# A change to a kernel

A Trainium2 kernel in Tile for eight cores. Each change is traced through the code before it is run; then its result is given, and at the end why.

## The inputs

From the reference program:

~~~python
kernel_name = 'mk_cond_resid_d2_seqx_r2_4241dc'
~~~

The reference program's inputs, by name, type and shape, before any split over the cores:

~~~text
x: bfloat16 [64, 128, 512]
cond_2048: bfloat16 [64, 1024]
L0_cond_W_in: bfloat16 [2048, 512]
L0_cond_W_conv: bfloat16 [1024, 1, 4]
L0_cond_b_conv: bfloat16 [1024]
L0_cond_ln_g: bfloat16 [1024]
L0_cond_ln_b: bfloat16 [1024]
L0_cond_W_xproj: bfloat16 [48, 1024]
L0_cond_W_dt: bfloat16 [16, 16]
L0_cond_b_dt: bfloat16 [16]
L0_cond_A_log: bfloat16 [16]
L0_cond_D: bfloat16 [1024]
L0_cond_W_out: bfloat16 [512, 1024]
L1_cond_q_weight: bfloat16 [512, 512]
L1_cond_k_weight: bfloat16 [512, 512]
L1_cond_v_weight: bfloat16 [512, 512]
L1_cond_w_weight: bfloat16 [512, 512]
L1_cond_u_weight: bfloat16 [512, 512]
~~~

## The kernel

This version passes the check below.

~~~python
import numpy as np
import ml_dtypes
import concourse.bass as bass
from concourse import mybir, dve_ops
BF = mybir.dt.bfloat16
F32 = mybir.dt.float32
AF = mybir.ActivationFunctionType
ALU = mybir.AluOpType
AX = mybir.AxisListType
NB, T, DM, DI, DS = 8, 128, 512, 1024, 16
NT = 8
NH = 16
def input_shard_spec():
    c = ("core_a", "core_b", "hbm")
    return {"x": (c, None, None), "cond_2048": (c, None)}
def _consts():
    p = np.arange(128)
    cols = {}
    cols["ident"] = np.eye(128)
    cols["mb"] = (p[:, None] % 8 == np.arange(8)[None]).astype(np.float32)
    cols["mt"] = (p[:, None] // 8 == np.arange(16)[None]).astype(np.float32)
    cols["gm"] = (p[:, None] // 16 == np.arange(8)[None]).astype(np.float32)
    cols["od"] = (p[:, None] % 16 == np.arange(16)[None]).astype(np.float32)
    sel = np.zeros((128, 128))
    sel[:8] = (np.arange(8)[:, None] == p[None] % 8)
    cols["sel"] = sel
    oh = np.zeros((128, 128))
    oh[:16] = (np.arange(16)[:, None] == p[None] % 16)
    cols["ohT"] = oh
    e = np.zeros((128, 4, 128))
    for ob in range(4):
        e[p % 32 == ob, ob, :] = 1
    cols["eh"] = e.reshape(128, 512)
    cols["ones"] = np.ones((128, 128))
    off, arrs, o = {}, [], 0
    for k, a in cols.items():
        off[k] = (o, o + a.shape[1])
        o += a.shape[1]
        arrs.append(a)
    return np.concatenate(arrs, 1).astype(ml_dtypes.bfloat16), off
def kernel(tc, ins, outs):
    from contextlib import ExitStack
    nc = tc.nc
    out = outs[0]
    x, cond = ins["x"], ins["cond_2048"]
    W = {k[3:]: v for k, v in ins.items() if k.startswith("L")}
    V, S, G, PE = nc.vector, nc.scalar, nc.gpsimd, nc.tensor
    es = ExitStack()
    with es:
        cp = es.enter_context(tc.sbuf_pool(name="cp", bufs=1))
        sp = es.enter_context(tc.sbuf_pool(name="sp", bufs=2))
        s1 = es.enter_context(tc.sbuf_pool(name="s1", bufs=1))
        sg3 = es.enter_context(tc.sbuf_pool(name="sg3", bufs=3))
        pu = es.enter_context(tc.psum_pool(name="pu", bufs=2))
        py = es.enter_context(tc.psum_pool(name="py", bufs=1))
        pw = es.enter_context(tc.psum_pool(name="pw", bufs=2))
        dp = es.enter_context(tc.tile_pool(name="dp", bufs=1, space=bass.MemoryType.DRAM))
        def PW():
            return pw.tile([128, 512], F32, name="w")
        carr, off = _consts()
        ct = cp.tile([128, carr.shape[1]], BF, name="ct")
        C = {k: ct[:, a:b] for k, (a, b) in off.items()}
        ident, mb, mt, gm, od = C["ident"], C["mb"], C["mt"], C["gm"], C["od"]
        sel, ohT, ones = C["sel"][0:8, :], C["ohT"][0:16, :], C["ones"]
        xrow = [None] * NT
        def load_x(i):
            xrow[i] = sg3.tile([128, 512], BF, name="xrow", bufs=4)
            nc.sync.dma_start(xrow[i][:], x[:, 16 * i:16 * i + 16, :].rearrange("b t m -> t b m"))
        winT = cp.tile([128, 4, 2 * DI], BF, name="winT")
        win = W["cond_W_in"]
        wxT = cp.tile([128, 8, 48], BF, name="wxT")
        condt = cp.tile([8, 1024], BF, name="condt")
        wcv = cp.tile([128, 8, 4], BF, name="wcv")
        lng = cp.tile([128, 8], BF, name="lng")
        lnb = cp.tile([128, 8], BF, name="lnb")
        gb2 = cp.tile([2, 1024], BF, name="gb2")
        bcv = cp.tile([1, 1024], BF, name="bcv")
        ab = cp.tile([16, 2], BF, name="ab")
        wxd = cp.tile([16, 1024], BF, name="wxd")
        wdtT = cp.tile([16, 16], BF, name="wdtT")
        Drep = cp.tile([128, 1024], BF, name="Drep")
        load_x(0)
        def win_t(h):
            nc.sync.dma_start_transpose(winT[:, :, h * 512:(h + 1) * 512], win[h * 512:(h + 1) * 512, :])
        win_t(0)
        win_t(1)
        nc.sync.dma_start_transpose(wxT[:], W["cond_W_xproj"][:, :])
        win_t(2)
        win_t(3)
        with nc.allow_non_contiguous_dma(reason="small vectors"):
            S.dma_start(ct[:], nc.inline_tensor(carr, name="kconst")[:, :])
            G.dma_start(wcv[:], W["cond_W_conv"].rearrange("(a p) o k -> p a (o k)", p=128))
            S.dma_start(condt[:], cond[:, :])
            G.dma_start(lng[:], W["cond_ln_g"].rearrange("(a p) -> p a", p=128))
            S.dma_start(bcv[:], W["cond_b_conv"].rearrange("(a p) -> a p", a=1))
            G.dma_start(lnb[:], W["cond_ln_b"].rearrange("(a p) -> p a", p=128))
            S.dma_start(wxd[:], W["cond_W_xproj"][32:48, :])
            G.dma_start(wdtT[:], W["cond_W_dt"].rearrange("e f -> f e"))
            G.dma_start(ab[:, 0:1], W["cond_A_log"].rearrange("(p a) -> p a", a=1))
            G.dma_start(ab[:, 1:2], W["cond_b_dt"].rearrange("(p a) -> p a", a=1))
            G.dma_start(gb2[0:1, :], W["cond_ln_g"].rearrange("(a p) -> a p", a=1))
            G.dma_start(gb2[1:2, :], W["cond_ln_b"].rearrange("(a p) -> a p", a=1))
            G.dma_start(Drep[:], W["cond_D"].rearrange("(a p) -> a p", a=1).broadcast_to([128, 1024]))
        load_x(1)
        zer = cp.tile([128, 16], F32, name="zer")
        V.memset(zer[:], 0.0)
        onep = cp.tile([128, 1], F32, name="onep")
        V.memset(onep[:], 1.0)
        g0 = sg3.tile([128, 1024], F32, name="g")
        V.memset(g0[:], 0.0)
        nhalf = cp.tile([128, 1], F32, name="nhalf")
        phalf = cp.tile([128, 1], F32, name="phalf")
        V.memset(nhalf[:], -0.5)
        V.memset(phalf[:], 0.5)
        dcv = cp.tile([128, 4, 8, 128], BF, name="dcv")
        dg = cp.tile([128, 8, 128], BF, name="dg")
        idb = ident.unsqueeze(1).to_broadcast([128, 8, 128])
        R = cp.tile([128, 8, 51], BF, name="R")
        Rr = cp.tile([128, 8, 100], BF, name="Rr")
        SR = cp.tile([128, 100], F32, name="SR")
        a01 = cp.tile([128, 1], F32, name="a01")
        bdt = cp.tile([128, 1], F32, name="bdt")
        bc = lambda ap, n: ap.unsqueeze(2).to_broadcast([128, 8, n])
        def setup_conv():
            for k in range(4):
                V.tensor_tensor(dcv[:, k, :, :], idb, wcv[:, :, k:k + 1].to_broadcast([128, 8, 128]), ALU.mult)
        def setup_stats():
            pd = PW()
            for a in range(8):
                PE.matmul(pd[:, a * 16:(a + 1) * 16], wxd[:, a * 128:(a + 1) * 128], wdtT[:], start=True, stop=True)
            wxc = cp.tile([128, 8, 48], BF, name="wxc")
            V.tensor_copy(wxc[:, :, 0:32], wxT[:, :, 0:32])
            V.tensor_copy(wxc[:, :, 32:48], pd[:, 0:128].rearrange("p (a e) -> p a e", a=8))
            V.tensor_tensor(Rr[:, :, 0:48], wxc[:], bc(lng[:], 48), ALU.mult)
            V.tensor_tensor(Rr[:, :, 51:99], wxc[:], bc(lnb[:], 48), ALU.mult)
            V.memset(Rr[:, :, 48:49], -1.0 / 1024)
            V.tensor_tensor(Rr[:, :, 49:50], bc(lng[:], 1), bc(lng[:], 1), ALU.mult)
            V.tensor_tensor(Rr[:, :, 50:51], bc(lng[:], 1), bc(lnb[:], 1), ALU.mult)
            V.tensor_tensor(Rr[:, :, 99:100], bc(lnb[:], 1), bc(lnb[:], 1), ALU.mult)
            pr = PW()
            for a in range(8):
                PE.matmul(pr[:, 0:100], ones, Rr[:, a, :], start=a == 0, stop=a == 7)
            V.tensor_copy(SR[:], pr[:, 0:100])
            SRm = cp.tile([128, 51], F32, name="SRm")
            V.tensor_scalar(SRm[:], SR[:, 0:51], -1.0 / 1024, None, ALU.mult)
            V.memset(SRm[:, 48:49], 0.0)
            V.tensor_tensor(R[:], Rr[:, :, 0:51], SRm[:].unsqueeze(1).to_broadcast([128, 8, 51]), ALU.add)
            V.tensor_scalar(R[:, :, 49:51], R[:, :, 49:51], 2.0, None, ALU.mult)
            pa = PW()
            PE.matmul(pa[:, 0:2], ohT, ab[:], start=True, stop=True)
            V.tensor_copy(bdt[:], pa[:, 1:2])
            S.activation(a01[:], pa[:, 0:1], AF.Tanh)
            V.tensor_scalar(a01[:], a01[:], -0.01, None, ALU.mult)
            V.tensor_tensor(dg[:], idb, lng[:].unsqueeze(2).to_broadcast([128, 8, 128]), ALU.mult)
        xrp = [None]
        st8 = [dict() for _ in range(NT)]
        Pprev = [onep[:, 0:1]]
        def gen_xT(i):
            d = st8[i]
            pt = pw.tile([128, 1024], BF, name="w")
            for k in range(4):
                PE.transpose(pt[:, k * 128:(k + 1) * 128], xrow[i][:, k * 128:(k + 1) * 128], ident)
            xTi = sp.tile([128, 4, 128], BF, name="xTi")
            S.copy(xTi[:], pt[:, 0:512].rearrange("p (k t) -> p k t", k=4))
            d["xTi"] = xTi
        def gen_A1(i):
            d = st8[i]
            E = V if i == 0 else G
            gen_xT(i)
            xr = sp.tile([128, 8, 152], BF, name="xr")
            if i == 0:
                G.memset(xr[:, :, 0:24], 0.0)
            else:
                G.tensor_copy(xr[:, :, 0:24], xrp[0][:, :, 128:152])
            xrp[0] = xr
            yield 240, 1, False
            xTi = d["xTi"]
            for hf in range(2):
                p = PW()
                for q in range(4):
                    a = hf * 4 + q
                    o = p[:, q * 128:(q + 1) * 128]
                    for k in range(4):
                        PE.matmul(o, winT[:, k, a * 128:(a + 1) * 128], xTi[:, k, :], start=k == 0, stop=False)
                    PE.matmul(o, condt[:, a * 128:(a + 1) * 128], sel, start=False, stop=True)
                    if q == 1:
                        yield 560, 0, True
                S.copy(xr[:, hf * 4:hf * 4 + 4, 24:152], p[:].rearrange("p (q t) -> p q t", q=4))
                yield 560, hf, False
            xc = sp.tile([128, 8, 128], BF, name="xc")
            sq = s1.tile([128, 8, 128], BF, name="sq")
            for hf in range(2):
                p = PW()
                for q in range(4):
                    a = hf * 4 + q
                    o = p[:, q * 128:(q + 1) * 128]
                    for k in range(4):
                        s0 = 24 - 8 * (3 - k)
                        PE.matmul(o, dcv[:, k, a, :], xr[:, a, s0:s0 + 128], start=k == 0, stop=False)
                    PE.matmul(o, bcv[:, a * 128:(a + 1) * 128], C["ones"][0:1, :], start=False, stop=True)
                    if q == 1:
                        yield 560, 0, True
                hs = slice(hf * 4, hf * 4 + 4)
                S.activation(xc[:, hs, :], p[:].rearrange("p (q t) -> p q t", q=4), AF.Silu)
                if i == 0:
                    V.tensor_tensor(sq[:, hs, :], xc[:, hs, :], xc[:, hs, :], ALU.mult)
                else:
                    S.activation(sq[:, hs, :], xc[:, hs, :], AF.Square)
                yield 560, 2 * hf, False
            ps = PW()
            for a in range(8):
                PE.matmul(ps[:, 0:51], xc[:, a, :], R[:, a, :], start=a == 0, stop=a == 7)
            for a in range(8):
                PE.matmul(ps[:, 64:66], sq[:, a, :], Rr[:, a, 48:50], start=a == 0, stop=a == 7)
            s = sp.tile([128, 66], F32, name="s")
            S.copy(s[:, 0:51], ps[:, 0:51])
            S.copy(s[:, 64:66], ps[:, 64:66])
            d.update(xc=xc, s=s)
            yield 450, 1, False
        def gen_gate(i):
            d = st8[i]
            gt = sp.tile([128, 8, 128], BF, name="gt")
            xTi = d["xTi"]
            for hf in range(2):
                p = PW()
                for q in range(4):
                    a = 8 + hf * 4 + q
                    for k in range(4):
                        PE.matmul(p[:, q * 128:(q + 1) * 128], winT[:, k, a * 128:(a + 1) * 128], xTi[:, k, :],
                                  start=k == 0, stop=k == 3)
                    if q == 1:
                        yield 450, 0, True
                S.activation(gt[:, hf * 4:hf * 4 + 4, :], p[:].rearrange("p (q t) -> p q t", q=4), AF.Silu)
                yield 450, 0, False
            d["gt"] = gt
        def gen_A2(i):
            d = st8[i]
            E = V if i == 0 else G
            xc, s = d["xc"], d["s"]
            w = sp.tile([128, 64], F32, name="wk")
            cc = iter(range(64))
            col = lambda: (lambda c: w[:, c:c + 1])(next(cc))
            nm = s[:, 48:49]
            v1, v2, rstd, std, a_, na, t_, n1, nrm = [col() for _ in range(9)]
            E.tensor_scalar(v1, nm, nm, s[:, 64:65], ALU.mult, ALU.add)
            E.tensor_scalar(v2, v1, -1.0, 0.0, ALU.mult, ALU.max)
            E.tensor_scalar(v2, v2, 1e-5, 0.0, ALU.add, ALU.add)
            G.tensor_tensor(rstd, v2, nhalf[:], ALU.pow)
            bcd = sp.tile([128, 48], F32, name="bcd")
            E.tensor_scalar(bcd[:], s[:, 0:48], rstd, 0.0, ALU.mult, ALU.add)
            E.tensor_tensor(bcd[:], bcd[:], SR[:, 51:99], ALU.add)
            vc = sp.tile([128, 2, 8, 16], BF, name="vc")
            for q, c0 in ((0, 32), (1, 16)):
                E.tensor_tensor(vc[:, q, :, :], bcd[:, c0:c0 + 16].unsqueeze(1).to_broadcast([128, 8, 16]),
                                mb.unsqueeze(2).to_broadcast([128, 8, 16]), ALU.mult)
            E.tensor_tensor(std, v2, rstd, ALU.mult)
            ms = sp.tile([128, 2], BF, name="ms")
            E.tensor_copy(ms[:, 0:1], nm)
            E.tensor_copy(ms[:, 1:2], std)
            yield 0, 3, False
            pc = PW()
            for q in range(2):
                PE.matmul(pc[:, q * 16:(q + 1) * 16], vc[:, q, :, :].rearrange("p b d -> p (b d)"), mt, start=True, stop=True)
            ad = sp.tile([128, 16], F32, name="ad")
            cT = sp.tile([128, 16], F32, name="cT")
            S.activation(ad[:], pc[:, 0:16], AF.Tanh, bias=bdt[:, 0:1])
            E.tensor_scalar(ad[:], ad[:], a01[:, 0:1], 1.0, ALU.mult, ALU.add)
            S.copy(cT[:], pc[:, 16:32])
            pm = pw.tile([128, 1024], BF, name="w")
            PE.transpose(pm[0:2, 0:128], ms[:], ident)
            msT = sp.tile([2, 128], BF, name="msT")
            S.copy(msT[:], pm[0:2, 0:128])
            E.tensor_scalar(a_, SR[:, 49:50], nm, s[:, 49:50], ALU.mult, ALU.subtract)
            E.tensor_scalar(na, a_, nm, s[:, 65:66], ALU.mult, ALU.subtract)
            E.tensor_scalar(t_, na, rstd, s[:, 50:51], ALU.mult, ALU.subtract)
            E.tensor_scalar(n1, t_, rstd, SR[:, 99:100], ALU.mult, ALU.subtract)
            E.tensor_scalar(n1, n1, -1.0, 0.0, ALU.mult, ALU.max)
            E.tensor_scalar(n1, n1, 1.0, 0.0, ALU.min, ALU.add)
            G.tensor_tensor(nrm, n1, phalf[:], ALU.pow)
            E.tensor_scalar(bcd[:, 0:16], bcd[:, 0:16], nrm, rstd, ALU.mult, ALU.mult)
            yield 120, 1, False
            P = sp.tile([128, 16], F32, name="P")
            V.tensor_tensor_scan(P[:], ad[:], zer[:], Pprev[0], ALU.mult, ALU.add)
            Pprev[0] = P[:, 15:16]
            iP = sp.tile([128, 16], F32, name="iP")
            V.reciprocal(iP[:], P[:])
            w2 = sp.tile([128, 16, 8], BF, name="w2")
            E.tensor_tensor(w2[:], iP[:].unsqueeze(2).to_broadcast([128, 16, 8]),
                            gm.unsqueeze(1).to_broadcast([128, 16, 8]), ALU.mult)
            yield 0, 0, False
            xn = sp.tile([128, 1024], BF, name="xn")
            for hf in range(2):
                p = PW()
                for q in range(4):
                    a = hf * 4 + q
                    o = p[:, q * 128:(q + 1) * 128]
                    PE.matmul(o, xc[:, a, :], dg[:, a, :], start=True, stop=False)
                    PE.matmul(o, msT[:], gb2[:, a * 128:(a + 1) * 128], start=False, stop=True)
                S.copy(xn[:, hf * 512:(hf + 1) * 512], p[:])
                yield 460, hf, False
            pi = PW()
            PE.matmul(pi[:, 0:16], w2[:].rearrange("p t b -> p (t b)"), od, start=True, stop=True)
            bdp = sp.tile([128, 16], F32, name="bdp")
            S.copy(bdp[:], pi[:, 0:16])
            E.tensor_tensor(bdp[:], bdp[:], bcd[:, 0:16], ALU.mult)
            vu = sp.tile([128, 8, 16], BF, name="vu")
            E.tensor_tensor(vu[:], bdp[:].unsqueeze(1).to_broadcast([128, 8, 16]),
                            mb.unsqueeze(2).to_broadcast([128, 8, 16]), ALU.mult)
            ub = sp.tile([128, 16, 128], BF, name="ub")
            hi = sp.tile([128, 16], F32, name="hi")
            lo = sp.tile([128, 16], F32, name="lo")
            cb = sp.tile([128, 16, 8], BF, name="cb")
            for q in range(4):
                E.tensor_tensor(ub[:, 4 * q:4 * q + 4, :],
                                vu[:].rearrange("p b d -> p (b d)").unsqueeze(1).to_broadcast([128, 4, 128]),
                                mt[:, 4 * q:4 * q + 4].unsqueeze(2).to_broadcast([128, 4, 128]), ALU.mult)
                if q == 0:
                    G.tensor_scalar(hi[:], iP[:], 10.0, 0.0, ALU.mult, ALU.add)
                    G.tensor_scalar(lo[:], iP[:], -10.0, 0.0, ALU.mult, ALU.add)
                    G.tensor_tensor(cT[:], cT[:], P[:], ALU.mult)
                    G.tensor_tensor(cb[:], cT[:].unsqueeze(2).to_broadcast([128, 16, 8]),
                                    gm.unsqueeze(1).to_broadcast([128, 16, 8]), ALU.mult)
            yield 30, 0, False
            xnD = s1.tile([128, 1024], BF, name="xnD")
            dr = sp.tile([128, 128], BF, name="dr")
            S.activation(dr[:], ident, AF.Copy, scale=rstd)
            d.update(ub=ub, hi=hi, lo=lo, cb=cb, xn=xn, xnD=xnD, dr=dr)
        gcur = [g0]
        us = {}
        def emit_u(i, t):
            if t >= 16:
                i, t = i + 1, t - 16
            if i >= NT:
                return
            d = st8[i]
            u = pu.tile([128, 1024], F32, name="u")
            for hf in range(2):
                PE.matmul(u[:, hf * 512:(hf + 1) * 512], d["ub"][:, t, :], d["xn"][:, hf * 512:(hf + 1) * 512],
                          start=True, stop=True)
            us[(i, t)] = u
        def emit_y(i, t, g):
            d = st8[i]
            if t == 0:
                d["y"] = py.tile([128, 8, 128], F32, name="y")
            y = d["y"]
            gv = g[:].bitcast(BF).rearrange("p (j two) -> p j two", two=2)
            for a in range(8):
                PE.matmul(y[:, a, 8 * t:8 * t + 8], gv[:, a * 128:(a + 1) * 128, 1], d["cb"][:, t, :],
                          start=t == 0 and a % 4 == 0, stop=False, skip_group_check=True)
        def emit_D(i):
            d = st8[i]
            for a in range(8):
                PE.matmul(d["y"][:, a, :], d["xnD"][:, a * 128:(a + 1) * 128], d["dr"][:], start=False, stop=True,
                          skip_group_check=True)
        def emit_yg(i):
            d = st8[i]
            yg = s1.tile([128, 8, 128], BF, name="yg")
            V.tensor_tensor(yg[:], d["y"][:], d["gt"][:], ALU.mult)
            d["yg"] = yg
        class Fill:
            def __init__(self):
                self.gens, self.held, self.now = [], None, 0
            def add(self, g):
                self.gens.append([g, self.now])
            def _run(self, e):
                try:
                    cost, delay, hold = next(e[0])
                except StopIteration:
                    if e in self.gens:
                        self.gens.remove(e)
                    self.held = None
                    return 0
                e[1] = self.now + delay
                self.held = e if hold else None
                return cost
            def step(self, budget):
                while budget > 0:
                    e = self.held
                    if e is None:
                        ready = [g for g in self.gens if g[1] <= self.now]
                        if not ready:
                            break
                        e = ready[0]
                    budget -= self._run(e)
                self.now += 1
            def finish(self, g):
                while any(e[0] is g for e in self.gens):
                    e = self.held or [e for e in self.gens if e[0] is g][0]
                    self._run(e)
            def drain(self):
                while self.gens:
                    self._run(self.held or self.gens[0])
        F = Fill()
        woT = cp.tile([128, 8, 512], BF, name="woT")
        lw = {n: cp.tile([128, 4, 512], BF, name=f"l{n}T") for n in "qkvuw"}
        s1rep = cp.tile([128, 512], BF, name="s1rep")
        qkdc = cp.tile([128, 4, 8], F32, name="qkdc")
        vrep = cp.tile([128, 512], BF, name="vrep")
        udw = cp.tile([128, 512], BF, name="udw")
        winv = cp.tile([128, 512], BF, name="winv")
        wdr = cp.tile([128, 8, 512], BF, name="wdr")
        wd_d = dp.tile([8, 512], BF, name="wd_d")
        def load_L1():
            nc.sync.dma_start_transpose(woT[:], W["cond_W_out"][:, :])
            for n in "qkvuw":
                nc.sync.dma_start_transpose(lw[n][:], W[f"cond_{n}_weight"][:, :])
        def gen_L1():
            pt = pw.tile([128, 1024], BF, name="w")
            for a in range(8):
                PE.transpose(pt[:, a * 8:(a + 1) * 8], condt[:, a * 128:(a + 1) * 128], ident[0:8, 0:8])
            cT2 = cp.tile([128, 8, 8], BF, name="cT2")
            S.activation(cT2[:], pt[:, 0:64].rearrange("p (a b) -> p a b", a=8), AF.Square)
            srep = cp.tile([128, 8, 16, 8], BF, name="srep")
            for a in range(8):
                G.tensor_copy(srep[:, a, :, :], cT2[:, a, :].unsqueeze(1).to_broadcast([128, 16, 8]))
            yield 300, 0, False
            s2rep = s1.tile([128, 512], BF, name="s2rep", tag="jk")
            for q, dst in ((0, s1rep), (1, s2rep)):
                p = PW()
                PE.matmul(p[:], sel, condt[:, q * 512:(q + 1) * 512], start=True, stop=True)
                S.copy(dst[:], p[:])
                yield 220, 0, False
            rq = cp.tile([128, 64], F32, name="rq")
            for j, n in enumerate("qk"):
                w2 = sp.tile([128, 4, 512], BF, name="wsq", tag="big")
                for h in range(2):
                    S.activation(w2[:, 2 * h:2 * h + 2, :], lw[n][:, 2 * h:2 * h + 2, :], AF.Square)
                yield 0, 2, False
                pq = PW()
                for o in range(4):
                    for k in range(4):
                        PE.matmul(pq[:, o * 8:o * 8 + 8], w2[:, k, o * 128:(o + 1) * 128], cT2[:, k, :], start=k == 0, stop=k == 3)
                V.tensor_scalar(rq[:, j * 32:j * 32 + 32], pq[:, 0:32], 1e-8, None, ALU.add)
                yield 400, 0, False
            G.tensor_tensor(rq[:, 0:32], rq[:, 0:32], rq[:, 32:64], ALU.mult)
            rt = {}
            for n in "vuw":
                w2 = sp.tile([128, 4, 512], BF, name="wsq", tag="big")
                for h in range(2):
                    S.activation(w2[:, 2 * h:2 * h + 2, :], lw[n][:, 2 * h:2 * h + 2, :], AF.Square)
                yield 0, 2, False
                a0 = 0 if n == "v" else 4
                p = PW()
                for k in range(4):
                    PE.matmul(p[:], srep[:, a0 + k, :, :].rearrange("p t b -> p (t b)"), w2[:, k, :], start=k == 0, stop=k == 3)
                    if k == 1:
                        yield 430, 0, True
                rt[n] = (s1 if n == "w" else sp).tile([128, 512], F32, name="rt" + n, tag="sk2" if n == "w" else "xs")
                V.tensor_scalar(rt[n][:], p[:], 1e-8, None, ALU.add)
                yield 430, 0, False
            yield 0, 1, False
            S.activation(rq[:, 0:32], rq[:, 0:32], AF.Sqrt)
            for n in "vuw":
                S.activation(rt[n][:], rt[n][:], AF.Sqrt)
            yield 0, 3, False
            V.reciprocal(rq[:, 0:32], rq[:, 0:32])
            G.tensor_scalar(qkdc[:].rearrange("p o b -> p (o b)"), rq[:, 0:32], 32.0 ** -0.5, 0.0, ALU.mult, ALU.add)
            G.tensor_copy(winv[:], rt["w"][:])
            V.reciprocal(rt["v"][:], rt["v"][:])
            G.tensor_tensor(vrep[:], rt["v"][:], s2rep[:], ALU.mult)
            yield 0, 1, False
            V.reciprocal(rt["u"][:], rt["u"][:])
            G.tensor_tensor(udw[:], rt["u"][:], rt["w"][:], ALU.mult)
            yield 0, 1, False
            wdb = cp.tile([8, 512], BF, name="wdb")
            with nc.allow_low_precision(reason="bf16 scale"):
                V.reciprocal(wdb[:], rt["w"][0:8, :])
            nc.sync.dma_start(wd_d[:], wdb[:])
            nc.sync.dma_start(wdr[:].rearrange("p b o -> p (b o)"),
                              wd_d[:].rearrange("b o -> (b o)").unsqueeze(0).broadcast_to([128, 4096]))
            yield 0, 0, False
        qT = cp.tile([128, 4, NB, T], BF, name="qT")
        kT = cp.tile([128, 4, NB, T], BF, name="kT")
        vbm = cp.tile([128, NB, 512], BF, name="vbm")
        bbm = cp.tile([128, NB, 512], BF, name="bbm")
        v_d = dp.tile([T, NB, 512], BF, name="v_d")
        b_d = dp.tile([T, NB, 512], BF, name="b_d")
        def gen_E(i):
            d = st8[i]
            last = i == NT - 1
            E = V if last else G
            p = PW()
            PE.matmul(p[:], ident, xrow[i][:], start=True, stop=False)
            for a in range(8):
                PE.matmul(p[:], d["yg"][:, a, :], woT[:, a, :], start=False, stop=a == 7)
                if a in (2, 5):
                    yield 700, 0, True
            x1 = sp.tile([128, 512], BF, name="x1")
            S.copy(x1[:], p[:])
            xs = sp.tile([128, 512], F32, name="xs")
            E.tensor_tensor(xs[:], x1[:], s1rep[:], ALU.mult)
            yield 430, 2, False
            w = sp.tile([128, 8], F32, name="wk2")
            jk = s1.tile([128, 512], BF, name="jk")
            nm, e2, v1, rs, nb = [w[:, c:c + 1] for c in range(5)]
            S.activation(jk[:], xs[:], AF.Copy, scale=-1.0 / 512, accum_out=nm)
            S.activation(jk[:], xs[:], AF.Square, scale=512.0 ** -0.5, accum_out=e2)
            E.tensor_scalar(v1, nm, nm, e2, ALU.mult, ALU.subtract)
            E.tensor_scalar(v1, v1, -1.0, 0.0, ALU.mult, ALU.max)
            E.tensor_scalar(v1, v1, 1e-5, 0.0, ALU.add, ALU.add)
            G.tensor_tensor(rs, v1, nhalf[:], ALU.pow)
            E.tensor_tensor(nb, nm, rs, ALU.mult)
            yield 0, 3, False
            xl = s1.tile([128, 512], BF, name="xl")
            S.activation(xl[:], xs[:], AF.Identity, bias=nb, scale=rs)
            yield 0, 1, False
            pt = pw.tile([128, 1024], BF, name="w")
            for k in range(4):
                PE.transpose(pt[:, k * 128:(k + 1) * 128], xl[:, k * 128:(k + 1) * 128], ident)
            xlT = sp.tile([128, 4, 128], BF, name="xlT")
            S.copy(xlT[:], pt[:, 0:512].rearrange("p (k t) -> p k t", k=4))
            yield 230, 1, False
            tb = slice(16 * i, 16 * i + 16)
            for n, dst in (("q", qT), ("k", kT)):
                p = PW()
                for o in range(4):
                    for k in range(4):
                        PE.matmul(p[:, o * 128:(o + 1) * 128], lw[n][:, k, o * 128:(o + 1) * 128], xlT[:, k, :],
                                  start=k == 0, stop=k == 3)
                    if o == 1:
                        yield 450, 0, True
                for o in range(4):
                    dv = dst[:, o, :, tb].rearrange("p b t -> p t b")
                    sv = p[:, o * 128:(o + 1) * 128].rearrange("p (t b) -> p t b", b=8)
                    if n == "q":
                        V.tensor_tensor(dv, sv, qkdc[:, o, :].unsqueeze(1).to_broadcast([128, 16, 8]), ALU.mult)
                    else:
                        S.copy(dv, sv)
                yield 450, 0, False
            p = PW()
            for k in range(4):
                PE.matmul(p[:], xlT[:, k, :], lw["v"][:, k, :], start=k == 0, stop=k == 3)
                if k == 1:
                    yield 430, 0, True
            vs = sp.tile([128, 512], BF, name="vs")
            V.tensor_tensor(vs[:], p[:], vrep[:], ALU.mult)
            nc.sync.dma_start(v_d[tb, :, :].rearrange("t b o -> (t b) o"), vs[:])
            nc.sync.dma_start(vbm[tb, :, :], v_d[tb, :, :])
            yield 430, 1, False
            pt = pw.tile([128, 1024], BF, name="w")
            for k in range(4):
                PE.transpose(pt[:, k * 128:(k + 1) * 128], vs[:, k * 128:(k + 1) * 128], ident)
            vT = sp.tile([128, 4, 128], BF, name="vT")
            S.copy(vT[:], pt[:, 0:512].rearrange("p (k t) -> p k t", k=4))
            yield 230, 1, False
            p = PW()
            for k in range(4):
                PE.matmul(p[:], vT[:, k, :], lw["u"][:, k, :], start=k == 0, stop=k == 3)
                if k == 1:
                    yield 430, 0, True
            sk = s1.tile([128, 512], BF, name="sk")
            S.copy(sk[:], p[:])
            bs = sp.tile([128, 512], BF, name="bs")
            sk2 = s1.tile([128, 512], F32, name="sk2")
            xw = s1.tile([128, 512], F32, name="xw")
            G.tensor_tensor(xw[:], x1[:], winv[:], ALU.mult)
            E.tensor_tensor(sk2[:], sk[:], udw[:], ALU.mult)
            E.tensor_tensor(bs[:], sk2[:], xw[:], ALU.add)
            nc.sync.dma_start(b_d[tb, :, :].rearrange("t b o -> (t b) o"), bs[:])
            nc.sync.dma_start(bbm[tb, :, :], b_d[tb, :, :])
            yield 430, 0, False
        mpad = [cp.tile([128, 4, 32], BF, name=f"mpad{j}") for j in range(2)]
        at_st = [dict() for _ in range(NB)]
        def attn_S(b):
            mp = mpad[b % 2]
            for r2 in range(2):
                p = pu.tile([128, 2, 4, 128], F32, name="u")
                for o in range(4):
                    for rr in range(2):
                        r = r2 * 2 + rr
                        PE.matmul(p[:, rr, o, :], qT[32 * r:32 * r + 32, o, b, :], kT[32 * r:32 * r + 32, o, b, :],
                                  start=True, stop=True)
                V.tensor_reduce(mp[:, 2 * r2:2 * r2 + 2, 0:4], p[:], AX.X, ALU.max, negate=True)
        def attn_mT(b):
            pt = pw.tile([128, 1024], BF, name="w")
            PE.transpose(pt[:, 0:128], mpad[b % 2][:].rearrange("p r c -> p (r c)"), ident)
            mT = sp.tile([128, 128], BF, name="mT")
            S.copy(mT[:], pt[:, 0:128])
            at_st[b]["mT"] = mT
        def attn_T(b):
            mT = at_st[b]["mT"]
            PT = sp.tile([128, 4, 4, 128], BF, name="PT", tag="big")
            for r2 in range(2):
                p = pu.tile([128, 2, 4, 128], F32, name="u")
                for o in range(4):
                    for z in range(2):
                        for rr in range(2):
                            r = r2 * 2 + rr
                            rs = slice(32 * r, 32 * r + 32)
                            if z == 0:
                                PE.matmul(p[:, rr, o, :], kT[rs, o, b, :], qT[rs, o, b, :], start=True, stop=False)
                            else:
                                PE.matmul(p[:, rr, o, :], C["eh"][rs, o * 128:(o + 1) * 128], mT[rs, :], start=False, stop=True)
                S.activation(PT[:, 2 * r2:2 * r2 + 2, :, :], p[:], AF.Exp)
            at_st[b]["PT"] = PT
        def attn_V(b):
            PT = at_st[b]["PT"]
            pv = py.tile([128, 8, 128], F32, name="y")
            pvv = pv[:].rearrange("p a t -> p (a t)")
            for h in range(NH):
                o, r = h // 4, h % 4
                PE.matmul(pvv[:, h * 32:(h + 1) * 32], PT[:, r, o, :], vbm[:, b, h * 32:(h + 1) * 32], start=True, stop=True)
                PE.matmul(pvv[:, 512 + h:513 + h], PT[:, r, o, :], ones[:, 0:1], start=True, stop=True)
            rc = sp.tile([128, 16], F32, name="rc")
            V.reciprocal(rc[:], pvv[:, 512:528])
            at = sp.tile([128, 16, 32], BF, name="at", tag="vs")
            V.tensor_tensor(at[:], pvv[:, 0:512].rearrange("p (h d) -> p h d", h=16),
                            rc[:].unsqueeze(2).to_broadcast([128, 16, 32]), ALU.mult)
            at_st[b]["at"] = at
        def attn_aT(b):
            pt = pw.tile([128, 1024], BF, name="w")
            atf = at_st[b]["at"][:].rearrange("p h d -> p (h d)")
            for k in range(4):
                PE.transpose(pt[:, k * 128:(k + 1) * 128], atf[:, k * 128:(k + 1) * 128], ident)
            aT = sp.tile([128, 4, 128], BF, name="aT", tag="vT")
            S.copy(aT[:], pt[:, 0:512].rearrange("p (k t) -> p k t", k=4))
            at_st[b]["aT"] = aT
        def attn_W(b):
            aT = at_st[b]["aT"]
            p = PW()
            PE.matmul(p[:], ident, bbm[:, b, :], start=True, stop=False)
            for k in range(4):
                PE.matmul(p[:], aT[:, k, :], lw["w"][:, k, :], start=False, stop=k == 3)
            fin = sp.tile([128, 512], BF, name="fin", tag="bs")
            V.tensor_tensor(fin[:], p[:], wdr[:, b, :], ALU.mult)
            at_st[b]["fin"] = fin
        def run_all(g):
            for _ in g:
                pass
        ENG = mybir.EngineType
        with tc.manual_schedule(engines={ENG.PE, ENG.DVE, ENG.Activation, ENG.Pool}):
            setup_conv()
            gA = gen_A1(0)
            next(gA)
            next(gA)
            next(gA)
            next(gA)
            next(gA)
            setup_stats()
            run_all(gA)
            run_all(gen_A2(0))
            load_L1()
            G.memset(mpad[0][:], 0.0)
            G.memset(mpad[1][:], 0.0)
            emit_u(0, 0)
            emit_u(0, 1)
            a1n = gen_A1(1)
            g_gate0 = gen_gate(0)
            F.add(g_gate0)
            F.add(a1n)
            a2n = None
            for i in range(NT):
                d = st8[i]
                G.tensor_tensor(d["xnD"][:], d["xn"][:], Drep[:], ALU.mult)
                if i + 2 < NT:
                    load_x(i + 2)
                if i > 0 and i + 1 < NT:
                    a2n = gen_A2(i + 1)
                    F.add(a2n)
                if i > 0:
                    F.add(gen_gate(i))
                late = None
                for t in range(16):
                    g = sg3.tile([128, 1024], F32, name="g")
                    V.custom_op(dve_ops.TENSOR_ADD_SAT, out=g[:], in0=gcur[0][:], in1=us[(i, t)][:],
                                s0=d["hi"][:, t:t + 1], s1=d["lo"][:, t:t + 1])
                    gcur[0] = g
                    if t == 0 and i > 0:
                        emit_yg(i - 1)
                        F.add(gen_E(i - 1))
                    if t == 1 and i > 0 and i + 2 < NT:
                        F.add(gen_A1(i + 2))
                    if i == 0 and t == 2:
                        F.add(gen_L1())
                    if i == 0 and t == 8:
                        F.finish(a1n)
                        a2n = gen_A2(1)
                        F.gens.insert(0, [a2n, F.now])
                        F.add(gen_A1(2))
                    if t == 14 and i + 1 < NT:
                        F.finish(a2n)
                    emit_u(i, t + 2)
                    if t == 0:
                        late = g
                        F.step(700)
                        continue
                    if t == 1:
                        emit_y(i, 0, late)
                    emit_y(i, t, g)
                    F.step(400 if t == 1 else 800)
                F.drain()
                emit_D(i)
            emit_yg(NT - 1)
            run_all(gen_E(NT - 1))
        ev2 = cp.tile([128, 2, 8, 512], BF, name="ev2", tag="winT")
        every = [cp.tile([128, 8, 512], BF, name=f"every{q}", tag=t)[:] for q, t in enumerate(("dcv", "woT"))]
        every += [ev2[:, 0], ev2[:, 1]]
        NQ = len(every)
        groups = [list(range(8))]
        ov = out.rearrange("(r b) t o -> b t r o", b=8)
        def gather(b):
            ev = every[b % NQ]
            with tc.collective(replica_groups=groups, shared_outs=[ev], sems=1) as cc:
                (recv,) = cc.sems
                n = cc.remote_dma_broadcast_einops(ev, at_st[b]["fin"][:], remote_sem=recv, repeat="R p f -> S p R f")
                cc.wait_inc(recv, n, acquire=[ev])
            nc.sync.dma_start(ov[b], ev)
        with tc.manual_schedule(engines={ENG.PE, ENG.DVE, ENG.Activation}):
            for b in range(NB + 3):
                if b < NB:
                    attn_S(b)
                if 0 <= b - 3:
                    attn_aT(b - 3)
                if 0 <= b - 2 < NB:
                    attn_V(b - 2)
                if 0 <= b - 1 < NB:
                    attn_T(b - 1)
                if 0 <= b - 3:
                    attn_W(b - 3)
                if b < NB:
                    attn_mT(b)
                if 0 <= b - 3:
                    gather(b - 3)
~~~

## The check

Each version is built for the chip and then run in the instruction-level simulator with its race detector on. The run must end, and the outputs must be finite and agree with the reference within bounds. A version can fail by a data race, a semaphore race, a deadlock, NaN or inf, wrong values, a read of memory that it has not written, or a refusal by the build. The simulator fills memory that was never written with NaN and refuses most reads of bytes that still belong to an earlier tile. Tile gives a tile its slot at its first write; tiles of one tag take their slots in the order in which the code first writes them, while other ready work may be reordered; a deadlock over slots is found when the kernel is built.

## Change 1, to the kernel above

~~~diff
--- before.py
+++ after.py
@@ -24,6 +24,13 @@
     sel = np.zeros((128, 128))
     sel[:8] = (np.arange(8)[:, None] == p[None] % 8)
     cols["sel"] = sel
+    tb = np.zeros((128, 2, 128))
+    for g in range(4):
+        for b in range(8):
+            tb[32 * g + b] = (p % 8 == b) & ((g == 0) | (p // 8 == g - 1))
+    tb[8] = 1
+    tb[32:, 1] = 0
+    cols["tb"] = tb.reshape(128, 256)
     oh = np.zeros((128, 128))
     oh[:16] = (np.arange(16)[:, None] == p[None] % 16)
     cols["ohT"] = oh
@@ -63,9 +70,13 @@
         ident, mb, mt, gm, od = C["ident"], C["mb"], C["mt"], C["gm"], C["od"]
         sel, ohT, ones = C["sel"][0:8, :], C["ohT"][0:16, :], C["ones"]
         xrow = [None] * NT
+        st8 = [dict() for _ in range(NT)]
         def load_x(i):
             xrow[i] = sg3.tile([128, 512], BF, name="xrow", bufs=4)
             nc.sync.dma_start(xrow[i][:], x[:, 16 * i:16 * i + 16, :].rearrange("b t m -> t b m"))
+            if i > 0:
+                st8[i]["xTi"] = sp.tile([128, 4, 128], BF, name="xTi")
+                nc.sync.dma_start_transpose(st8[i]["xTi"][:], xrow[i][:])
         winT = cp.tile([128, 4, 2 * DI], BF, name="winT")
         win = W["cond_W_in"]
         wxT = cp.tile([128, 8, 48], BF, name="wxT")
@@ -74,7 +85,7 @@
         lng = cp.tile([128, 8], BF, name="lng")
         lnb = cp.tile([128, 8], BF, name="lnb")
         gb2 = cp.tile([2, 1024], BF, name="gb2")
-        bcv = cp.tile([1, 1024], BF, name="bcv")
+        bcv = cp.tile([128, 8], BF, name="bcv")
         ab = cp.tile([16, 2], BF, name="ab")
         wxd = cp.tile([16, 1024], BF, name="wxd")
         wdtT = cp.tile([16, 16], BF, name="wdtT")
@@ -92,7 +103,7 @@
             G.dma_start(wcv[:], W["cond_W_conv"].rearrange("(a p) o k -> p a (o k)", p=128))
             S.dma_start(condt[:], cond[:, :])
             G.dma_start(lng[:], W["cond_ln_g"].rearrange("(a p) -> p a", p=128))
-            S.dma_start(bcv[:], W["cond_b_conv"].rearrange("(a p) -> a p", a=1))
+            S.dma_start(bcv[:], W["cond_b_conv"].rearrange("(a p) -> p a", p=128))
             G.dma_start(lnb[:], W["cond_ln_b"].rearrange("(a p) -> p a", p=128))
             S.dma_start(wxd[:], W["cond_W_xproj"][32:48, :])
             G.dma_start(wdtT[:], W["cond_W_dt"].rearrange("e f -> f e"))
@@ -121,6 +132,27 @@
         a01 = cp.tile([128, 1], F32, name="a01")
         bdt = cp.tile([128, 1], F32, name="bdt")
         bc = lambda ap, n: ap.unsqueeze(2).to_broadcast([128, 8, n])
+        tb2 = cp.tile([128, 1024], BF, name="tb2")
+        tembT = cp.tile([128, 8, 8], BF, name="tembT")
+        def setup_bias():
+            pt = pw.tile([128, 1024], BF, name="w")
+            for a in range(8):
+                PE.transpose(pt[:, a * 8:(a + 1) * 8], condt[:, a * 128:(a + 1) * 128], ident[0:8, 0:8])
+            V.tensor_copy(tembT[:], pt[:, 0:64].rearrange("p (a b) -> p a b", a=8))
+            cs = cp.tile([128, 8, 4], F32, name="cs")
+            V.tensor_scalar(cs[:, :, 3:4], wcv[:, :, 0:1], -1.0, None, ALU.mult)
+            V.tensor_tensor(cs[:, :, 2:3], cs[:, :, 3:4], wcv[:, :, 1:2], ALU.subtract)
+            V.tensor_tensor(cs[:, :, 1:2], cs[:, :, 2:3], wcv[:, :, 2:3], ALU.subtract)
+            V.tensor_tensor(cs[:, :, 0:1], wcv[:, :, 3:4], cs[:, :, 1:2], ALU.subtract)
+            tbT = cp.tile([128, 8, 4, 32], BF, name="tbT")
+            V.memset(tbT[:], 0.0)
+            V.tensor_tensor(tbT[:, :, :, 0:8], tembT[:].unsqueeze(2).to_broadcast([128, 8, 4, 8]),
+                            cs[:].unsqueeze(3).to_broadcast([128, 8, 4, 8]), ALU.mult)
+            V.tensor_copy(tbT[:, :, 0, 8:9], bcv[:].unsqueeze(2))
+            pt = pw.tile([128, 1024], BF, name="w")
+            for a in range(8):
+                PE.transpose(pt[:, a * 128:(a + 1) * 128], tbT[:, a, :, :].rearrange("p g b -> p (g b)"), ident)
+            S.copy(tb2[:], pt[:])
         def setup_conv():
             for k in range(4):
                 V.tensor_tensor(dcv[:, k, :, :], idb, wcv[:, :, k:k + 1].to_broadcast([128, 8, 128]), ALU.mult)
@@ -153,10 +185,11 @@
             V.tensor_scalar(a01[:], a01[:], -0.01, None, ALU.mult)
             V.tensor_tensor(dg[:], idb, lng[:].unsqueeze(2).to_broadcast([128, 8, 128]), ALU.mult)
         xrp = [None]
-        st8 = [dict() for _ in range(NT)]
         Pprev = [onep[:, 0:1]]
         def gen_xT(i):
             d = st8[i]
+            if i > 0:
+                return
             pt = pw.tile([128, 1024], BF, name="w")
             for k in range(4):
                 PE.transpose(pt[:, k * 128:(k + 1) * 128], xrow[i][:, k * 128:(k + 1) * 128], ident)
@@ -166,6 +199,7 @@
         def gen_A1(i):
             d = st8[i]
             E = V if i == 0 else G
+            tbs = C["tb"][:, 0:128] if i == 0 else C["tb"][:, 128:256]
             gen_xT(i)
             xr = sp.tile([128, 8, 152], BF, name="xr")
             if i == 0:
@@ -173,7 +207,7 @@
             else:
                 G.tensor_copy(xr[:, :, 0:24], xrp[0][:, :, 128:152])
             xrp[0] = xr
-            yield 240, 1, False
+            yield 0, 1, False
             xTi = d["xTi"]
             for hf in range(2):
                 p = PW()
@@ -181,12 +215,11 @@
                     a = hf * 4 + q
                     o = p[:, q * 128:(q + 1) * 128]
                     for k in range(4):
-                        PE.matmul(o, winT[:, k, a * 128:(a + 1) * 128], xTi[:, k, :], start=k == 0, stop=False)
-                    PE.matmul(o, condt[:, a * 128:(a + 1) * 128], sel, start=False, stop=True)
+                        PE.matmul(o, winT[:, k, a * 128:(a + 1) * 128], xTi[:, k, :], start=k == 0, stop=k == 3)
                     if q == 1:
-                        yield 560, 0, True
+                        yield 460, 0, True
                 S.copy(xr[:, hf * 4:hf * 4 + 4, 24:152], p[:].rearrange("p (q t) -> p q t", q=4))
-                yield 560, hf, False
+                yield 460, hf, False
             xc = sp.tile([128, 8, 128], BF, name="xc")
             sq = s1.tile([128, 8, 128], BF, name="sq")
             for hf in range(2):
@@ -197,9 +230,9 @@
                     for k in range(4):
                         s0 = 24 - 8 * (3 - k)
                         PE.matmul(o, dcv[:, k, a, :], xr[:, a, s0:s0 + 128], start=k == 0, stop=False)
-                    PE.matmul(o, bcv[:, a * 128:(a + 1) * 128], C["ones"][0:1, :], start=False, stop=True)
+                    PE.matmul(o, tb2[:, a * 128:(a + 1) * 128], tbs, start=False, stop=True)
                     if q == 1:
-                        yield 560, 0, True
+                        yield 460, 0, True
                 hs = slice(hf * 4, hf * 4 + 4)
                 S.activation(xc[:, hs, :], p[:].rearrange("p (q t) -> p q t", q=4), AF.Silu)
                 if i == 0:
@@ -360,8 +393,8 @@
         class Fill:
             def __init__(self):
                 self.gens, self.held, self.now = [], None, 0
-            def add(self, g):
-                self.gens.append([g, self.now])
+            def add(self, g, at=99):
+                self.gens.insert(at, [g, self.now])
             def _run(self, e):
                 try:
                     cost, delay, hold = next(e[0])
@@ -391,6 +424,7 @@
                 while self.gens:
                     self._run(self.held or self.gens[0])
         F = Fill()
+        BUDGET = 900
         woT = cp.tile([128, 8, 512], BF, name="woT")
         lw = {n: cp.tile([128, 4, 512], BF, name=f"l{n}T") for n in "qkvuw"}
         s1rep = cp.tile([128, 512], BF, name="s1rep")
@@ -405,15 +439,12 @@
             for n in "qkvuw":
                 nc.sync.dma_start_transpose(lw[n][:], W[f"cond_{n}_weight"][:, :])
         def gen_L1():
-            pt = pw.tile([128, 1024], BF, name="w")
-            for a in range(8):
-                PE.transpose(pt[:, a * 8:(a + 1) * 8], condt[:, a * 128:(a + 1) * 128], ident[0:8, 0:8])
             cT2 = cp.tile([128, 8, 8], BF, name="cT2")
-            S.activation(cT2[:], pt[:, 0:64].rearrange("p (a b) -> p a b", a=8), AF.Square)
-            srep = cp.tile([128, 8, 16, 8], BF, name="srep")
+            G.tensor_tensor(cT2[:], tembT[:], tembT[:], ALU.mult)
+            srep = s1.tile([128, 8, 16, 8], BF, name="srep", tag="yg")
             for a in range(8):
                 G.tensor_copy(srep[:, a, :, :], cT2[:, a, :].unsqueeze(1).to_broadcast([128, 16, 8]))
-            yield 300, 0, False
+            yield 0, 0, False
             s2rep = s1.tile([128, 512], BF, name="s2rep", tag="jk")
             for q, dst in ((0, s1rep), (1, s2rep)):
                 p = PW()
@@ -503,14 +534,34 @@
             yield 0, 3, False
             xl = s1.tile([128, 512], BF, name="xl")
             S.activation(xl[:], xs[:], AF.Identity, bias=nb, scale=rs)
-            yield 0, 1, False
-            pt = pw.tile([128, 1024], BF, name="w")
+            xlT = sp.tile([128, 4, 128], BF, name="xlT")
+            if last:
+                pt = pw.tile([128, 1024], BF, name="w")
+                for k in range(4):
+                    PE.transpose(pt[:, k * 128:(k + 1) * 128], xl[:, k * 128:(k + 1) * 128], ident)
+                S.copy(xlT[:], pt[:, 0:512].rearrange("p (k t) -> p k t", k=4))
+            else:
+                nc.sync.dma_start_transpose(xlT[:], xl[:])
+            yield 0, 4, False
+            tb = slice(16 * i, 16 * i + 16)
+            p = PW()
             for k in range(4):
-                PE.transpose(pt[:, k * 128:(k + 1) * 128], xl[:, k * 128:(k + 1) * 128], ident)
-            xlT = sp.tile([128, 4, 128], BF, name="xlT")
-            S.copy(xlT[:], pt[:, 0:512].rearrange("p (k t) -> p k t", k=4))
-            yield 230, 1, False
-            tb = slice(16 * i, 16 * i + 16)
+                PE.matmul(p[:], xlT[:, k, :], lw["v"][:, k, :], start=k == 0, stop=k == 3)
+                if k == 1:
+                    yield 430, 0, True
+            vs = sp.tile([128, 512], BF, name="vs")
+            V.tensor_tensor(vs[:], p[:], vrep[:], ALU.mult)
+            nc.sync.dma_start(v_d[tb, :, :].rearrange("t b o -> (t b) o"), vs[:])
+            nc.sync.dma_start(vbm[tb, :, :], v_d[tb, :, :])
+            vT = sp.tile([128, 4, 128], BF, name="vT")
+            if last:
+                pt = pw.tile([128, 1024], BF, name="w")
+                for k in range(4):
+                    PE.transpose(pt[:, k * 128:(k + 1) * 128], vs[:, k * 128:(k + 1) * 128], ident)
+                S.copy(vT[:], pt[:, 0:512].rearrange("p (k t) -> p k t", k=4))
+            else:
+                nc.sync.dma_start_transpose(vT[:], vs[:])
+            yield 430, 0, False
             for n, dst in (("q", qT), ("k", kT)):
                 p = PW()
                 for o in range(4):
@@ -527,22 +578,6 @@
                     else:
                         S.copy(dv, sv)
                 yield 450, 0, False
-            p = PW()
-            for k in range(4):
-                PE.matmul(p[:], xlT[:, k, :], lw["v"][:, k, :], start=k == 0, stop=k == 3)
-                if k == 1:
-                    yield 430, 0, True
-            vs = sp.tile([128, 512], BF, name="vs")
-            V.tensor_tensor(vs[:], p[:], vrep[:], ALU.mult)
-            nc.sync.dma_start(v_d[tb, :, :].rearrange("t b o -> (t b) o"), vs[:])
-            nc.sync.dma_start(vbm[tb, :, :], v_d[tb, :, :])
-            yield 430, 1, False
-            pt = pw.tile([128, 1024], BF, name="w")
-            for k in range(4):
-                PE.transpose(pt[:, k * 128:(k + 1) * 128], vs[:, k * 128:(k + 1) * 128], ident)
-            vT = sp.tile([128, 4, 128], BF, name="vT")
-            S.copy(vT[:], pt[:, 0:512].rearrange("p (k t) -> p k t", k=4))
-            yield 230, 1, False
             p = PW()
             for k in range(4):
                 PE.matmul(p[:], vT[:, k, :], lw["u"][:, k, :], start=k == 0, stop=k == 3)
@@ -630,12 +665,10 @@
         ENG = mybir.EngineType
         with tc.manual_schedule(engines={ENG.PE, ENG.DVE, ENG.Activation, ENG.Pool}):
             setup_conv()
+            setup_bias()
             gA = gen_A1(0)
-            next(gA)
-            next(gA)
-            next(gA)
-            next(gA)
-            next(gA)
+            for _ in range(5):
+                next(gA)
             setup_stats()
             run_all(gA)
             run_all(gen_A2(0))
@@ -644,21 +677,19 @@
             G.memset(mpad[1][:], 0.0)
             emit_u(0, 0)
             emit_u(0, 1)
-            a1n = gen_A1(1)
-            g_gate0 = gen_gate(0)
-            F.add(g_gate0)
-            F.add(a1n)
-            a2n = None
+            gA1 = {1: gen_A1(1)}
+            gA2, gg = {}, {0: gen_gate(0)}
+            F.add(gg[0])
+            F.add(gA1[1])
             for i in range(NT):
                 d = st8[i]
                 G.tensor_tensor(d["xnD"][:], d["xn"][:], Drep[:], ALU.mult)
                 if i + 2 < NT:
                     load_x(i + 2)
                 if i > 0 and i + 1 < NT:
-                    a2n = gen_A2(i + 1)
-                    F.add(a2n)
-                if i > 0:
-                    F.add(gen_gate(i))
+                    F.finish(gA1[i + 1])
+                    gA2[i + 1] = gen_A2(i + 1)
+                    F.add(gA2[i + 1], 0)
                 late = None
                 for t in range(16):
                     g = sg3.tile([128, 1024], F32, name="g")
@@ -667,18 +698,22 @@
                     gcur[0] = g
                     if t == 0 and i > 0:
                         emit_yg(i - 1)
-                        F.add(gen_E(i - 1))
+                        F.add(gen_E(i - 1), 1)
+                        gg[i] = gen_gate(i)
+                        F.add(gg[i], 2)
                     if t == 1 and i > 0 and i + 2 < NT:
-                        F.add(gen_A1(i + 2))
+                        gA1[i + 2] = gen_A1(i + 2)
+                        F.add(gA1[i + 2])
                     if i == 0 and t == 2:
                         F.add(gen_L1())
-                    if i == 0 and t == 8:
-                        F.finish(a1n)
-                        a2n = gen_A2(1)
-                        F.gens.insert(0, [a2n, F.now])
-                        F.add(gen_A1(2))
+                    if i == 0 and t == 7:
+                        F.finish(gA1[1])
+                        gA2[1] = gen_A2(1)
+                        F.add(gA2[1], 0)
+                        gA1[2] = gen_A1(2)
+                        F.add(gA1[2])
                     if t == 14 and i + 1 < NT:
-                        F.finish(a2n)
+                        F.finish(gA2[i + 1])
                     emit_u(i, t + 2)
                     if t == 0:
                         late = g
@@ -687,9 +722,10 @@
                     if t == 1:
                         emit_y(i, 0, late)
                     emit_y(i, t, g)
-                    F.step(400 if t == 1 else 800)
-                F.drain()
+                    F.step(600 if t == 1 else BUDGET)
+                F.finish(gg[i])
                 emit_D(i)
+            F.drain()
             emit_yg(NT - 1)
             run_all(gen_E(NT - 1))
         ev2 = cp.tile([128, 2, 8, 512], BF, name="ev2", tag="winT")
~~~

### Trace

1. The diff, hunk by hunk.
- `_consts` gains `tb`, [128,256], at the end of the `C` layout before `oh`.
- `st8` moves up. `load_x(i)` for i>0 also DMA-transposes `xrow` into `xTi` (`sp`, 2 slots).
- `bcv` becomes [128,8], loaded with p=128.
- `setup_bias` is new: `tembT`, `cs`, `tbT`, `tb2`, two `pw` banks.
- `gen_xT` returns early for i>0. `gen_A1` drops the `condt` matmul, and its conv bias matmul takes `tb2`/`tbs`.
- `Fill.add` inserts at an index; `BUDGET = 900`.
- `gen_L1` takes its squares from `tembT`; `srep` moves to `s1`, `tag="yg"`.
- `gen_E` transposes by DMA unless last, and does v before q and k.
- The main loop reorders its adds, and the per-tile `F.drain()` becomes `F.finish(gg[i])`, with one drain after the loop.

2. Does the bias arithmetic hold? cs3=-w0, cs2=-w0-w1, cs1=-w0-w1-w2, cs0=w3-cs1=w0+w1+w2+w3. Row group g=1 is nonzero only at p//8==0, so t=0 gets cs0+cs1=w3. t=1 gets cs0+cs2=w2+w3, t=2 gets w1+w2+w3, and later times get the full sum. That matches a zero pad of 24 columns. Row 8 carries `bcv` with a row of ones. For i>0, `tb[32:, 1] = 0` leaves the full sum plus the bias. Rows 9..31 of `tbT` are zero by the memset. `tb2` is filled by `S.copy(tb2[:], pt[:])` before the first conv. Values close.

3. Are the new operands legal? `pt` [128,1024] bf16 is 2 KiB, one bank, and transposes in bf16 match its dtype. `cs` is on V from SBUF. The DMA transposes issue from SP, 2-byte, into SBUF; the Trainium skill's DMA page ties plain transposes to SP/ACT, an SBUF destination and 2-byte data. All of them share the SP queue, so there are no two transposing streams. Nothing here fails.

4. Do the `xTi` slots jam? First-write order is xTi(1), xTi(0), xTi(2), xTi(3). xTi(2) needs xTi(0) free, whose last reader is gate(0), emitted at t=0..1 of tile 0, ahead of A1(2). xTi(3) needs gate(1), which stands ahead of A1(3) in `gens` and has delay 0 throughout. That closes, slots being taken from those that are free.

5. Which generators are still open when tile 0 ends, now that the drain is gone? The fill is run by hand, `now` equal to t.
- t=0 (700): gate 450+450. t=1 (600): gate 450+450.
- t=2 (900): gate ends; A1(1) yields 0, ready at 3; L1 runs its `srep` stage, two 220s, then the q squares, ready at 4.
- t=3: A1 460+460. t=4: 460+460, ready 5. t=5: 460+560. t=6: 460+560, ready 8. L1 gets nothing, since A1(1) is ahead in the list and exhausts the budget.
- t=7: `F.finish(gA1[1])`; list [A2(1), L1, A1(2)]. A2 yields, ready 10; L1 does the q sums (400), then the k squares, ready 9; A1(2) ready 8.
- t=8: A1(2) 460+460.
- t=9: L1 k sums 400, then v squares, ready 11; A1(2) 460+460.
- t=10: A2 120; A1(2) 460+560.
- t=11: A2 0, 460, 460.
- t=12: A2 30 and ends; L1 v 430+430, then u squares, ready 14; A1(2) 460, held.
- t=13: A1(2) 560, ready 15.
- t=14: L1 u 430+430, then w squares, ready 16.
- t=15: A1(2) 450. L1 is not ready.
So tile 0 ends with L1 stopped just before its w matmuls, which read `srep`. `F.finish(gg[0])` finds the gate gone, and `F.finish(gA1[2])` runs only A1(2).

6. What does tile 1 emit next? At t=0, `emit_yg(0)` writes `yg`, then `F.add(gen_E(i - 1), 1)` and `F.add(gg[i], 2)` give [A2(2), E(0), gate(1), L1]. A2 yields until 19; E(0) emits its `PE.matmul(p[:], d["yg"][:, a, :], ...)` group over t=0, 1 and 2. t=2..4 go to gate(1) and A2(2). L1 resumes at t=5, emitting `srep[:, a0 + k, :, :]` times the w squares then.

7. Does `yg` have a slot? `srep` is `s1.tile(..., tag="yg")` in a pool of bufs=1, so `yg(0)` waits for the release of `srep`. That release needs L1's w matmuls on PE. Under `manual_schedule` PE keeps the emitted order, and those matmuls stand behind E(0)'s matmuls, which read `yg(0)`. The cycle: `yg(0)` write on V → `srep` release → w matmuls on PE → E(0) matmuls on PE → `yg(0)` write. It closes upon itself.

8. Are there other cycles of the kind? `rt["v"]` and `rt["u"]` hold both `xs` slots of `sp`, written at tile 0 t=12 and t=14. E(0) writes its `xs` on G at tile 1 t=2, while `G.tensor_tensor(vrep[:], rt["v"][:], ...)` comes at about t=9 on the same Pool order. That is a second cycle. `jk` (one slot) is held by `s2rep` until that same `vrep` instruction, while E(0) writes `jk` on ScalarE at t=5, and its `e2` feeds Pool work ahead of `vrep`: a third.

9. Does E(0) also read L1 outputs too early? `s1rep` is written at tile 0 t=2. `vrep`, `qkdc` and `winv` are emitted at t=9 and `udw` at t=10, ahead of E(0)'s v stage at t=12 (delay 4 from t=8). Program order is right there, so no unwritten read comes first.

10. Weighing: the bias rewrite and the DMA transposes hold. The removed drain had kept L1 wholly ahead of `emit_yg(0)`; with `srep` on tag `yg`, the single slot is wanted while its old reader is queued behind the new tile's reader on PE. The order is fixed, so this is met on every schedule, and the slot cycle should be reported at build time as a deadlock.

Verdict before the run: it deadlocks (chance of passing: 4 in 100).

### Result

The version deadlocked.

~~~text
concourse.bass_interp.DeadlockException: Deadlock detected!
Tile xTi_1122 (needed by I-1123, InstDmaTransposeAnt from kernel.py::79) is waiting for a slot of tag 'xTi' (without tag= or offset=, a tile's tag is its name) of pool 'sp' (bufs=2); all of that tag's slots are held by xTi_152, xTi_482.
Tile yg_1126 (needed by I-1127, InstTensorTensor from kernel.py::391) is waiting for a slot of tag 'yg' (without tag= or offset=, a tile's tag is its name) of pool 's1' (bufs=1); all of that tag's slots are held by srep_565.
Tile xrow_2234 (needed by I-2235, InstDMACopy from kernel.py::76) is waiting for a slot of tag 'xrow' (without tag= or offset=, a tile's tag is its name) of pool 'sg3' (bufs=4); all of that tag's slots are held by xrow_1120, xrow_150, xrow_1688, xrow_480.
If the tiles on a line above must be live at the same time, raise bufs= for their tag or give some of them another tag.
Core 0, ins I-1148, InstMatmult from kernel.py::516 deadlocked waiting for instruction I-1127, InstTensorTensor from kernel.py::391 to complete in instruction I-1148
Core 0, ins I-1149, InstMatmult from kernel.py::516 deadlocked waiting for instruction I-1127, InstTensorTensor from kernel.py::391 to complete in instruction I-1149
Core 0, ins I-1149, InstMatmult from kernel.py::516 deadlocked waiting for instruction I-1148, InstMatmult from kernel.py::516 to start in instruction I-1149
Core 0, ins I-1150, InstMatmult from kernel.py::516 deadlocked waiting for instruction I-1149, InstMatmult from kernel.py::516 to start in instruction I-1150
Core 0, ins I-1152, InstCustomDveAnt from kernel.py::696 deadlocked waiting for instruction I-1127, InstTensorTensor from kernel.py::391 to start in instruction I-1152
Core 0, ins I-1154, InstMatmult from kernel.py::371 deadlocked waiting for instruction I-1150, InstMatmult from kernel.py::516 to start in instruction I-1154
[cut]
~~~

## Trying a fix

Step 7 found this fault: yg_1126 waits for srep_565, so I-1127 never runs, and matmul I-1148 waits for it. Step 8's `xs` and `jk` cycles share its source. The repair must emit all of `gen_L1` before `emit_yg(0)`; finishing it there covers all three tags without extra space.

~~~diff
--- before.py
+++ after.py
@@ -706,5 +706,6 @@
                         F.add(gA1[i + 2])
                     if i == 0 and t == 2:
-                        F.add(gen_L1())
+                        gL1 = gen_L1()
+                        F.add(gL1)
                     if i == 0 and t == 7:
                         F.finish(gA1[1])
@@ -725,4 +726,6 @@
                     F.step(600 if t == 1 else BUDGET)
                 F.finish(gg[i])
+                if i == 0:
+                    F.finish(gL1)
                 emit_D(i)
             F.drain()
~~~

The last readers of `srep`, `s2rep` and both `rt` tiles on `xs` now precede every instruction of E(0), so the three cycles open. No tile is added. By recount, E(0) ends at t=14 of tile 1, and later tiles follow the same pattern, so `yg` and `xrow` are released in time. `gate(1)` precedes A1(3), which frees `xTi`. The remaining risks are a tight SBUF total and a fault in the new bias or DMA transposes that the deadlock hid. Chance of passing: 85 in 100.

The patched version passed the check.

The run confirms that finishing L1 before `emit_yg(0)` removes the deadlock, and the change then passes whole; the patched version was not run on a chip. The patch cures the fault and gives up L1's overlap with tile 1, which is more than `yg` alone needs, though `xs` and `jk` need `vrep` early too. The try's "must emit all of `gen_L1`" is too strict: for these three cycles it is enough that L1 is emitted through the `vrep` product, since only `udw` and the `wdb` stage follow, and E(0)'s `xs` takes the slot of `rt["v"]`. The run proves neither cycle of step 8 separately. No other printed place needs the same mend: by recount each E(i) with i below 7 emits its last instruction within tile i + 1, and E(7) runs alone after the loop.

## Why change 1 failed

A tile in a one-slot tag may be written only after every reader of the tile before it has run, and under `manual_schedule` PE runs in emitted order. So where the old tile's last reader is on PE, it has to be emitted before any PE reader of the new tile. The rule comes from the message's slot lines and the code's order. Before the change, `srep` lay in `cp` under its own name, and the drain ended L1 within tile 0.

On a chip. The build stops while the instructions are being ordered, so no program exists and nothing reaches a chip.

The trace in hindsight. Steps 5 to 7 decided it: the hand run of `Fill` leaves L1 before its w matmuls, and a recount gives the same readiness times.

One false placement: step 1 puts `tb` "at the end of the `C` layout before `oh`"; it comes after `sel` and before `oh`, with `eh` and `ones` behind it.

Step 4 rightly finds that `xTi` alone closes: the patched version passes with its two slots, so the reported wait followed from the stuck PE queue. The `xs` and `jk` cycles of step 8 follow from the code, but the printed message names neither; the patched version opens them as well, since it emits the `vrep` product before E(0). The bias rewrite of step 2 is in the patched version, and its values passed the check.

To carry over. When a drain between stages is removed, or a tile joins a tag whose slots are all in use, run the generator schedule by hand. Check that the last reader of the tile whose slot is reused is emitted ahead of every instruction on the same in-order engine that writes the new tile or depends on that write.
